# A change to a kernel

A Trainium2 kernel in Tile for eight cores. Each change is traced through the code before it is run; then its result is given, and at the end why.

## The inputs

From the reference program:

~~~python
kernel_name = 'mk_xattn_ffn_d1_seqx_r4_24dd10'
~~~

The reference program's inputs, by name, type and shape, before any split over the cores:

~~~text
x: bfloat16 [4, 512, 512]
ctx_512: bfloat16 [4, 512, 128]
L0_ffn_gate_w: bfloat16 [8, 512]
L0_ffn_w1: bfloat16 [8, 512, 352]
L0_ffn_w2: bfloat16 [8, 352, 512]
L0_ffn_w3: bfloat16 [8, 512, 352]
L0_ffn_sw1: bfloat16 [512, 352]
L0_ffn_sw2: bfloat16 [352, 512]
L0_ffn_sw3: bfloat16 [512, 352]
~~~

## The kernel

This version passes the check below.

~~~python
import concourse.bass as bass
import concourse.tile as tile
from concourse import mybir
from concourse.libnrt import PhysicalAddress, get_dma_mask_from_physical, logical_to_physical_core_id
BF = mybir.dt.bfloat16
F32 = mybir.dt.float32
I32 = mybir.dt.int32
U32 = mybir.dt.uint32
ACT = mybir.ActivationFunctionType
OP = mybir.AluOpType
PE, ACTE, DVE, POOL, SP = (mybir.EngineType.PE, mybir.EngineType.Activation, mybir.EngineType.DVE,
                           mybir.EngineType.Pool, mybir.EngineType.SP)
NB = 2
NG = 8
GJ = 4
D = 16
E = 512
T = 512
H = 352
NE = 8
NCH = 22
SCH = 3
def input_shard_spec():
    return {
        "x": (("core_a", "core_b"), "hbm", None),
        "ctx_512": (("core_a", "core_b"), None, None),
    }
def kernel(tc: tile.TileContext, ins: dict, outs: list) -> None:
    nc = tc.nc
    x, ctx = ins["x"], ins["ctx_512"]
    gate_w = ins["L0_ffn_gate_w"]
    w1, w3, w2 = ins["L0_ffn_w1"], ins["L0_ffn_w3"], ins["L0_ffn_w2"]
    sw1, sw3, sw2 = ins["L0_ffn_sw1"], ins["L0_ffn_sw3"], ins["L0_ffn_sw2"]
    out = outs[0]
    with (
        tc.sbuf_pool(name="const", bufs=1) as cp,
        tc.sbuf_pool(name="work", bufs=2) as wp,
        tc.sbuf_pool(name="pexp", bufs=3) as pp,
        tc.psum_pool(name="ps_s", bufs=2) as ps_s,
        tc.psum_pool(name="ps_m", bufs=1) as ps_m,
        tc.psum_pool(name="ps_h", bufs=2) as ps_h,
    ):
        x_sb = cp.tile([128, NB, E], BF, name="x_sb")
        c_sb = cp.tile([128, 4, 128], BF, name="c_sb")
        g_sb = cp.tile([8, E], BF, name="g_sb")
        xr = x[0].rearrange("(b p) e -> b p e", p=128)
        nc.sync.dma_start(out=x_sb[:, 0, :], in_=xr[0])
        nc.scalar.dma_start(out=c_sb[:], in_=ctx[0].rearrange("(c p) e -> p c e", p=128))
        nc.sync.dma_start(out=x_sb[:, 1, :], in_=xr[1])
        nc.sync.dma_start(out=g_sb[:], in_=gate_w[:, :])
        w1s = cp.tile([128, 4, NE * H + H], BF, name="w1s")
        w3s = cp.tile([128, 4, NE * H + H], BF, name="w3s")
        w2s = cp.tile([128, NCH + SCH, E], BF, name="w2s")
        w2f = w2.rearrange("e h d -> (e h) d").rearrange("(c p) d -> p c d", p=128)
        nc.sync.dma_start(out=w1s[:, :, NE * H:], in_=sw1.rearrange("(p c) h -> p c h", c=4))
        nc.sync.dma_start(out=w3s[:, :, NE * H:], in_=sw3.rearrange("(p c) h -> p c h", c=4))
        nc.sync.dma_start(out=w2s[:, NCH:NCH + 2, :], in_=sw2[0:256].rearrange("(c p) d -> p c d", p=128))
        nc.sync.dma_start(out=w2s[0:96, NCH + 2, :], in_=sw2[256:352])
        for e in range(NE):
            nc.sync.dma_start(out=w1s[:, :, e * H:(e + 1) * H], in_=w1[e].rearrange("(p c) h -> p c h", c=4))
            nc.sync.dma_start(out=w3s[:, :, e * H:(e + 1) * H], in_=w3[e].rearrange("(p c) h -> p c h", c=4))
            if e % 2 == 0:
                lo, hi = (e // 2) * 6, min((e // 2) * 6 + 6, NCH)
                nc.sync.dma_start(out=w2s[:, lo:hi, :], in_=w2f[:, lo:hi, :])
        ident = cp.tile([128, 128], BF, name="ident")
        nc.gpsimd.memset(ident[:], 1.0)
        nc.gpsimd.affine_select(out=ident[:], in_=ident[:], compare_op=OP.is_equal, fill=0.0,
                                base=0, pattern=[[-1, 128]], channel_multiplier=1)
        iota8 = cp.tile([128, 8], F32, name="iota8")
        nc.gpsimd.iota(iota8[:], pattern=[[1, 8]], base=0, channel_multiplier=0,
                       allow_small_or_imprecise_dtypes=True)
        kx = cp.tile([128, 4, NG, 32], BF, name="kx")
        nc.gpsimd.memset(kx[:, :, :, 16:32], 0.0)
        nc.gpsimd.memset(kx[:, :, :, 16:17], 1.0)
        nc.scalar.copy(kx[:, :, :, 0:16], c_sb[:].rearrange("p c (g d) -> p c g d", d=16))
        xq = cp.tile([128, NB, 2, 4, 4, 32], BF, name="xq")
        for b in range(NB):
            for G in range(2):
                nc.gpsimd.memset(xq[:, b, G, :, :, 16:32], 0.0)
        esel = cp.tile([128, NE, H], BF, name="esel")
        nc.gpsimd.memset(esel[:], 1.0)
        nc.gpsimd.affine_select(out=esel[:], in_=esel[:], compare_op=OP.is_equal, fill=0.0,
                                base=0, pattern=[[-1, NE], [0, H]], channel_multiplier=1)
        cpad = cp.tile([128, NB, 128], BF, name="cpad")
        nc.gpsimd.memset(cpad[:], 0.0)
        def rstd_of(var, tag):
            v = wp.tile([128, 1], F32, tag=tag + "v")
            vh = wp.tile([128, 1], F32, tag=tag + "vh")
            yi = wp.tile([128, 1], I32, tag=tag + "yi")
            a = wp.tile([128, 1], F32, tag=tag + "a")
            ys = [wp.tile([128, 1], F32, tag=tag + f"y{i}", name=f"{tag}y{i}") for i in range(3)]
            nc.vector.tensor_scalar(v[:], var, 1e-5, None, OP.add)
            nc.vector.tensor_scalar(vh[:], v[:], 0.5, None, OP.mult)
            nc.vector.tensor_scalar(yi[:], v[:].bitcast(I32), 1, None, OP.arith_shift_right)
            nc.vector.tensor_scalar(ys[0][:].bitcast(I32), yi[:], -1.0, float(0x5F3759DF), OP.mult, OP.add)
            y = ys[0]
            for i in (1, 2):
                nc.vector.tensor_scalar(a[:], y[:], y[:], vh[:], OP.mult, OP.mult)
                nc.vector.tensor_scalar(ys[i][:], a[:], 1.5, y[:], OP.subtract, OP.mult)
                y = ys[i]
            return y
        def layernorm(src, dsts, tag):
            st = wp.tile([128, 6], F32, tag=tag + "st")
            mv = wp.tile([128, 2], F32, tag=tag + "mv")
            nc.vector.bn_stats(st[:], src)
            nc.vector.bn_aggr(mv[:], st[:])
            r = rstd_of(mv[:, 1:2], tag)
            for dst, part in dsts:
                nc.vector.tensor_scalar(dst, part, mv[:, 0:1], r[:], OP.subtract, OP.mult)
        kT = cp.tile([128, 2, T], BF, name="kT")
        qT = cp.tile([128, NB, 2, 4, 128], BF, name="qT")
        ones = cp.tile([128, 1], BF, name="ones")
        nc.gpsimd.memset(ones[:], 1.0)
        def k_transposes():
            tp = ps_h.tile([128, 2, T], BF, tag="h", name="tpk")
            for G in range(2):
                for c in range(4):
                    nc.tensor.transpose(tp[:, G, c * 128:(c + 1) * 128], kx[:, c, G * 4:G * 4 + 4, :], ident[:])
            nc.scalar.copy(kT[:], tp[:])
        def q_norm(b):
            xv = x_sb[:, b, :].rearrange("p (G r i d) -> p G i r d", G=2, r=4, i=4)
            layernorm(x_sb[:, b, :], [(xq[:, b, G, :, :, 0:16], xv[:, G]) for G in range(2)], "n")
        def q_transposes(b, split):
            tp = ps_h.tile([128, 2, 4, 128], BF, tag="h", name="tpq")
            for G in range(2):
                for i in range(4):
                    nc.tensor.transpose(tp[:, G, i, :], xq[:, b, G, i].rearrange("p r d -> p (r d)"), ident[:])
            nc.vector.tensor_copy(qT[:, b], tp[:])
        K2_LIMIT = 182.0
        flag = cp.tile([1, 1], I32, name="flag")
        def guard_flag():
            sq = wp.tile([128, 32, 16], F32, tag="sq", bufs=1)
            k2 = wp.tile([128, 32], F32, tag="k2", bufs=1)
            km = wp.tile([128, 1], F32, tag="km", bufs=1)
            fl = wp.tile([128, 1], BF, tag="fl", bufs=1)
            nc.scalar.activation(sq[:], c_sb[:].rearrange("p c (g d) -> p (c g) d", d=16), ACT.Square)
            nc.vector.tensor_reduce(k2[:], sq[:], axis=mybir.AxisListType.X, op=OP.add)
            nc.vector.tensor_reduce(km[:], k2[:], axis=mybir.AxisListType.X, op=OP.max)
            nc.vector.tensor_scalar(fl[:], km[:], K2_LIMIT, None, OP.is_le)
            fp = ps_h.tile([1, 1], F32, tag="h", name="fp")
            nc.tensor.matmul(fp[:], lhsT=fl[:], rhs=ones[:], start=True, stop=True)
            nc.vector.tensor_copy(flag[:], fp[:])
            return nc.values_load(flag[0:1, 0:1], engines=[PE, DVE], min_val=0, max_val=128)
        def guard(b, safe_rows):
            with tc.If(safe_rows < 128):
                mx = wp.tile([128, 2, 4, 4], F32, tag="mx", bufs=1)
                for half in range(2):
                    for i in range(4):
                        for p in range(2):
                            s_ps = ps_s.tile([128, 2, T], F32, tag="s", name="g_ps")
                            for rr in range(2):
                                r0 = 32 * (2 * p + rr)
                                nc.tensor.matmul(s_ps[:, rr, :], lhsT=qT[r0:r0 + 32, b, half, i, :],
                                                 rhs=kT[r0:r0 + 32, half, :], start=True, stop=True)
                            nc.vector.tensor_reduce(mx[:, half, i, 2 * p:2 * p + 2], s_ps[:],
                                                    axis=mybir.AxisListType.X, op=OP.max)
                nc.vector.tensor_scalar(xq[:, b, :, :, :, 16], mx[:], -1.0, None, OP.mult)
                q_transposes(b, False)
        y1 = cp.tile([128, NB, E], F32, name="y1")
        tiles = [(b, half, i, p) for b in range(NB) for half in range(2) for i in range(4) for p in range(2)]
        s_of, p_of, o_of = {}, {}, {}
        def qk(j):
            b, half, i, p = tiles[j]
            s_of[j] = s_ps = ps_s.tile([128, 2, 4, 128], F32, tag="s", name="s_ps")
            for c in range(4):
                for rr in range(2):
                    r0 = 32 * (2 * p + rr)
                    nc.tensor.matmul(s_ps[:, rr, c, :],
                                     lhsT=kT[r0:r0 + 32, half, c * 128:(c + 1) * 128],
                                     rhs=qT[r0:r0 + 32, b, half, i, :],
                                     start=True, stop=True)
        def expo(j):
            p_of[j] = pe = pp.tile([128, 2, 4, 128], BF, tag="p", name="pe")
            nc.scalar.activation(pe[:], s_of.pop(j)[:], ACT.Exp, scale=0.25)
        def pv(j):
            b, half, i, p = tiles[j]
            if (i, p) == (0, 0):
                o_of[0] = ps_m.tile([128, 16, 17], F32, tag="o", name="o_ps")
            o_ps, pe = o_of[0], p_of.pop(j)
            for rr in range(2):
                for c in range(4):
                    nc.tensor.matmul(o_ps[:, (2 * p + rr) * 4 + i, :], lhsT=pe[:, rr, c, :],
                                     rhs=kx[:, c, half * 4 + 2 * p + rr, 0:17], start=(c == 0), stop=(c == 3))
            if (i, p) == (3, 1):
                r = wp.tile([128, 16], F32, tag="r")
                at = wp.tile([128, 16, D], F32, tag="at")
                nc.vector.reciprocal(r[:], o_ps[:, :, 16])
                nc.vector.tensor_tensor(at[:], o_ps[:, :, 0:16], r[:].unsqueeze(2).to_broadcast([128, 16, D]), OP.mult)
                sl = slice(half * 256, half * 256 + 256)
                nc.vector.tensor_tensor(y1[:, b, sl], at[:].rearrange("p h d -> p (h d)"), x_sb[:, b, sl], OP.add)
        gT = cp.tile([128, 4, 8], BF, name="gT")
        def gate_setup():
            tp = ps_h.tile([128, 4, 8], BF, tag="h", name="tpg")
            gr = g_sb[:].rearrange("e (p c) -> e c p", c=4)
            for c in range(4):
                nc.tensor.transpose(tp[:, c, :], gr[:, c, :], ident[0:8, 0:8])
            nc.vector.tensor_copy(gT[:], tp[:])
        x2T = cp.tile([128, NB, 4, 128], BF, name="x2T")
        cT = cp.tile([128, NB, 128], BF, name="cT")
        def route(b):
            xn2 = wp.tile([128, E], BF, tag="xn2")
            layernorm(y1[:, b, :], [(xn2[:], y1[:, b, :])], "m")
            yield
            xr2 = xn2[:].rearrange("p (d c) -> p c d", c=4)
            tp = ps_h.tile([128, 4, 128], BF, tag="h", name="tpx")
            for c in range(4):
                nc.tensor.transpose(tp[:, c, :], xr2[:, c, :], ident[:])
            nc.vector.tensor_copy(x2T[:, b], tp[:])
            yield
            lg = ps_h.tile([128, 8], F32, tag="h", name="lg")
            for c in range(4):
                nc.tensor.matmul(lg[:], lhsT=x2T[:, b, c, :], rhs=gT[:, c, :], start=(c == 0), stop=(c == 3))
            th = wp.tile([128, 8], F32, tag="th")
            s = wp.tile([128, 8], F32, tag="sg")
            m8 = wp.tile([128, 8], F32, tag="m8")
            i8 = wp.tile([128, 8], U32, tag="i8")
            idf = wp.tile([128, 2], F32, tag="idf")
            den = wp.tile([128, 1], F32, tag="den")
            rc = wp.tile([128, 1], F32, tag="rc")
            wk = wp.tile([128, 2], F32, tag="wk")
            e1 = wp.tile([128, 8], F32, tag="e1")
            e2 = wp.tile([128, 8], F32, tag="e2")
            nc.scalar.activation(th[:], lg[:], ACT.Tanh, scale=0.5)
            nc.vector.tensor_scalar(s[:], th[:], 0.5, 0.5, OP.mult, OP.add)
            nc.vector.max(m8[:], s[:])
            nc.vector.max_index(i8[:], m8[:], s[:])
            nc.vector.tensor_copy(idf[:], i8[:, 0:2])
            nc.vector.tensor_scalar(den[:], m8[:, 0:1], m8[:, 1:2], 1e-20, OP.add, OP.add)
            nc.vector.reciprocal(rc[:], den[:])
            nc.vector.tensor_scalar(wk[:], m8[:, 0:2], rc[:], 1.25, OP.mult, OP.mult)
            nc.vector.tensor_scalar(e1[:], iota8[:], idf[:, 0:1], wk[:, 0:1], OP.is_equal, OP.mult)
            nc.vector.tensor_scalar(e2[:], iota8[:], idf[:, 1:2], wk[:, 1:2], OP.is_equal, OP.mult)
            nc.vector.tensor_add(cpad[:, b, 0:8], e1[:], e2[:])
            yield
            tc_ps = ps_h.tile([128, 128], BF, tag="h", name="tc_ps")
            nc.tensor.transpose(tc_ps[:], cpad[:, b, :], ident[:])
            nc.vector.tensor_copy(cT[:, b], tc_ps[:])
        ob = cp.tile([128, NB, E], BF, name="ob")
        order = [NCH, NCH + 1, NCH + 2] + list(range(NCH))
        ef = esel[:].rearrange("p e h -> p (e h)")
        def ffn(b):
            y_ps = ps_m.tile([128, E], F32, tag="y", name="y_ps")
            hps, acts = {}, {}
            def up(n):
                ch = order[n]
                rows = 96 if ch == NCH + 2 else 128
                hs = slice(ch * 128, ch * 128 + rows)
                hps[n] = hp = ps_h.tile([128, 3, 128], F32, tag="h", name="hp")
                for i, w in enumerate((w1s, w3s)):
                    for c in range(4):
                        nc.tensor.matmul(hp[0:rows, i, :], lhsT=w[:, c, hs], rhs=x2T[:, b, c, :],
                                         start=(c == 0), stop=(c == 3))
                if ch < NCH:
                    nc.tensor.matmul(hp[:, 2, :], lhsT=ef[:, hs], rhs=cT[:, b, :], start=True, stop=True)
            def act(n):
                ch, hp = order[n], hps.pop(n)
                rows = 96 if ch == NCH + 2 else 128
                t = wp.tile([128, 128], F32, tag="t", bufs=3, name="t")
                m1 = wp.tile([128, 128], F32, tag="m1", bufs=3, name="m1")
                acts[n] = a = wp.tile([128, 128], BF, tag="a", bufs=4, name="a")
                nc.scalar.activation(t[0:rows], hp[0:rows, 0, :], ACT.Tanh, scale=0.5)
                nc.vector.scalar_tensor_tensor(m1[0:rows], t[0:rows], 1.0, hp[0:rows, 0, :], OP.add, OP.mult)
                if ch < NCH:
                    m2 = wp.tile([128, 128], F32, tag="m2", bufs=3, name="m2")
                    nc.vector.tensor_tensor(m2[:], m1[:], hp[:, 1, :], OP.mult)
                    nc.vector.tensor_tensor(a[:], m2[:], hp[:, 2, :], OP.mult)
                else:
                    nc.vector.scalar_tensor_tensor(a[0:rows], m1[0:rows], 0.5, hp[0:rows, 1, :], OP.mult, OP.mult)
            def down(n):
                ch, a = order[n], acts.pop(n)
                rows = 96 if ch == NCH + 2 else 128
                nc.tensor.matmul(y_ps[:], lhsT=a[0:rows], rhs=w2s[0:rows, ch, :],
                                 start=(n == 0), stop=(n == len(order) - 1))
            for n in range(len(order) + 2):
                if 0 <= n - 1 < len(order):
                    act(n - 1)
                if n < len(order):
                    up(n)
                if n >= 2:
                    down(n - 2)
                yield
            nc.vector.tensor_add(ob[:, b, :], y_ps[:], y1[:, b, :])
        every = cp.tile([128, 7, NB, E], BF, name="every")
        of = out[:, :, :].flatten_outer_dims().rearrange("(r b p) e -> b p r e", b=NB, p=128)
        def route_to_zero(arm):
            first = arm.logical - arm.logical % 8
            phys = [logical_to_physical_core_id(first + r, arm.node_id_4, trn_type="TRN2") for r in range(8)]
            return arm.logical % 8, [get_dma_mask_from_physical(p, phys[0]) for p in phys], phys[0]
        def send(cc, b):
            for arm in tc.SwitchCoreId([POOL, SP], n=512):
                rank, masks, zero = route_to_zero(arm)
                if rank:
                    pa = PhysicalAddress.from_phys(zero)
                    cc.remote_dma(every[:, rank - 1, b, :], ob[:, b, :], remote_sem=cc.sems[b],
                                  pid=pa.pnc, routing_id=pa.rid, dma_engine_mask=masks[rank])
                else:
                    nc.sync.dma_start(out=of[b, :, 0], in_=ob[:, b, :])
                    cc.wait_inc(cc.sems[b], sum(bin(m).count("1") for m in masks[1:]), acquire=[every[:, :, b, :]])
                    nc.sync.dma_start(out=of[b, :, 1:8], in_=every[:, :, b, :])
        def run(gen, n=10 ** 6):
            for _ in range(n):
                if next(gen, 0) == 0:
                    return
        with (
            tc.manual_schedule(engines={PE, ACTE, DVE}),
            tc.collective(replica_groups=[list(range(8))], shared_outs=[every[:]], sems=NB) as cc,
        ):
            warm = wp.tile([128, 1], F32, tag="warm", bufs=1)
            nc.scalar.activation(warm[:], ones[:], ACT.Exp)
            k_transposes()
            q_norm(0)
            q_transposes(0, True)
            safe_rows = guard_flag()
            guard(0, safe_rows)
            q_norm(1)
            q_transposes(1, True)
            gate_setup()
            guard(1, safe_rows)
            fill = {}
            r0, f0 = route(0), ffn(0)
            for j in (16, 19, 21, 24):
                fill[j] = lambda: run(r0, 1)
            for j in range(25, 32):
                fill[j] = lambda: run(f0, 1)
            qk(0)
            for j in range(32):
                expo(j)
                if j + 1 < 32:
                    qk(j + 1)
                if j:
                    pv(j - 1)
                if j in fill:
                    fill[j]()
            pv(31)
            r1, f1 = route(1), ffn(1)
            for _ in range(4):
                run(r1, 1)
                run(f0, 4)
            run(f0)
            cc.wait_entry_barrier(synchronizes=[every[:]])
            send(cc, 0)
            run(f1)
            send(cc, 1)
~~~

## The check

Each version is built for the chip and then run in the instruction-level simulator with its race detector on. The run must end, and the outputs must be finite and agree with the reference within bounds. A version can fail by a data race, a semaphore race, a deadlock, NaN or inf, wrong values, a read of memory that it has not written, or a refusal by the build. The simulator fills memory that was never written with NaN and refuses most reads of bytes that still belong to an earlier tile. Tile gives a tile its slot at its first write; tiles of one tag take their slots in the order in which the code first writes them, while other ready work may be reordered; a deadlock over slots is found when the kernel is built. The race detector takes semaphore waits and drains, with what follows from them, as order. Queue order serves between TensorE's matmuls and transposes, except in the row-tile case below; on another engine it does not order a compute instruction's write after an earlier compute instruction's read, whatever the distance. It also counts as data races, when nothing orders them, two engines on one PSUM bank and 32-partition quadrant, reads included; two matmuls from different row tiles of one tiling mode into one bank and quadrant; and two Pool instructions in which different Q7 cores both read or both write the same 16 partitions, the cores being counted from each operand's start partition. A wait on an engine's compute instruction covers its earlier compute instructions. Most reads of SBUF or PSUM bytes last written under another tensor's name are refused, padding included.

## Change 1, to the kernel above

~~~diff
--- before.py
+++ after.py
@@ -12,14 +12,14 @@
                            mybir.EngineType.Pool, mybir.EngineType.SP)
 NB = 2
 NG = 8
-GJ = 4
 D = 16
 E = 512
 T = 512
 H = 352
+HP = 384
 NE = 8
-NCH = 22
-SCH = 3
+CAP = 64
+NOV = 3
 def input_shard_spec():
     return {
         "x": (("core_a", "core_b"), "hbm", None),
@@ -48,41 +48,43 @@
         nc.scalar.dma_start(out=c_sb[:], in_=ctx[0].rearrange("(c p) e -> p c e", p=128))
         nc.sync.dma_start(out=x_sb[:, 1, :], in_=xr[1])
         nc.sync.dma_start(out=g_sb[:], in_=gate_w[:, :])
-        w1s = cp.tile([128, 4, NE * H + H], BF, name="w1s")
-        w3s = cp.tile([128, 4, NE * H + H], BF, name="w3s")
-        w2s = cp.tile([128, NCH + SCH, E], BF, name="w2s")
-        w2f = w2.rearrange("e h d -> (e h) d").rearrange("(c p) d -> p c d", p=128)
-        nc.sync.dma_start(out=w1s[:, :, NE * H:], in_=sw1.rearrange("(p c) h -> p c h", c=4))
-        nc.sync.dma_start(out=w3s[:, :, NE * H:], in_=sw3.rearrange("(p c) h -> p c h", c=4))
-        nc.sync.dma_start(out=w2s[:, NCH:NCH + 2, :], in_=sw2[0:256].rearrange("(c p) d -> p c d", p=128))
-        nc.sync.dma_start(out=w2s[0:96, NCH + 2, :], in_=sw2[256:352])
-        for e in range(NE):
-            nc.sync.dma_start(out=w1s[:, :, e * H:(e + 1) * H], in_=w1[e].rearrange("(p c) h -> p c h", c=4))
-            nc.sync.dma_start(out=w3s[:, :, e * H:(e + 1) * H], in_=w3[e].rearrange("(p c) h -> p c h", c=4))
-            if e % 2 == 0:
-                lo, hi = (e // 2) * 6, min((e // 2) * 6 + 6, NCH)
-                nc.sync.dma_start(out=w2s[:, lo:hi, :], in_=w2f[:, lo:hi, :])
+        w1s = cp.tile([128, 4, (NE + 1) * HP], BF, name="w1s")
+        w3s = cp.tile([128, 4, (NE + 1) * HP], BF, name="w3s")
+        w2s = cp.tile([128, NE + 1, 3, E], BF, name="w2s")
+        for e in (NE, *range(NE)):
+            a1, a3, a2 = (sw1, sw3, sw2) if e == NE else (w1[e], w3[e], w2[e])
+            nc.sync.dma_start(out=w1s[:, :, e * HP:e * HP + H], in_=a1.rearrange("(p c) h -> p c h", c=4))
+            nc.sync.dma_start(out=w3s[:, :, e * HP:e * HP + H], in_=a3.rearrange("(p c) h -> p c h", c=4))
+            nc.sync.dma_start(out=w2s[:, e, 0:2, :], in_=a2[0:256].rearrange("(c p) d -> p c d", p=128))
+            nc.sync.dma_start(out=w2s[0:96, e, 2, :], in_=a2[256:352])
+        ones = cp.tile([128, 128], BF, name="ones")
+        nc.gpsimd.memset(ones[:], 1.0)
         ident = cp.tile([128, 128], BF, name="ident")
-        nc.gpsimd.memset(ident[:], 1.0)
-        nc.gpsimd.affine_select(out=ident[:], in_=ident[:], compare_op=OP.is_equal, fill=0.0,
+        nc.gpsimd.affine_select(out=ident[:], in_=ones[:], compare_op=OP.is_equal, fill=0.0,
                                 base=0, pattern=[[-1, 128]], channel_multiplier=1)
-        iota8 = cp.tile([128, 8], F32, name="iota8")
-        nc.gpsimd.iota(iota8[:], pattern=[[1, 8]], base=0, channel_multiplier=0,
-                       allow_small_or_imprecise_dtypes=True)
         kx = cp.tile([128, 4, NG, 32], BF, name="kx")
         nc.gpsimd.memset(kx[:, :, :, 16:32], 0.0)
         nc.gpsimd.memset(kx[:, :, :, 16:17], 1.0)
-        nc.scalar.copy(kx[:, :, :, 0:16], c_sb[:].rearrange("p c (g d) -> p c g d", d=16))
+        nc.vector.tensor_copy(kx[:, :, :, 0:16], c_sb[:].rearrange("p c (g d) -> p c g d", d=16))
         xq = cp.tile([128, NB, 2, 4, 4, 32], BF, name="xq")
-        for b in range(NB):
+        for G in range(2):
+            nc.gpsimd.memset(xq[:, 0, G, :, :, 16:32], 0.0)
+        def late_constants():
             for G in range(2):
-                nc.gpsimd.memset(xq[:, b, G, :, :, 16:32], 0.0)
-        esel = cp.tile([128, NE, H], BF, name="esel")
-        nc.gpsimd.memset(esel[:], 1.0)
-        nc.gpsimd.affine_select(out=esel[:], in_=esel[:], compare_op=OP.is_equal, fill=0.0,
-                                base=0, pattern=[[-1, NE], [0, H]], channel_multiplier=1)
-        cpad = cp.tile([128, NB, 128], BF, name="cpad")
-        nc.gpsimd.memset(cpad[:], 0.0)
+                nc.gpsimd.memset(xq[:, 1, G, :, :, 16:32], 0.0)
+            nc.gpsimd.iota(iota8[:], pattern=[[1, 8]], base=0, channel_multiplier=0,
+                           allow_small_or_imprecise_dtypes=True)
+            nc.gpsimd.iota(slots[:], pattern=[[1, CAP]], base=1, channel_multiplier=0,
+                           allow_small_or_imprecise_dtypes=True)
+            nc.gpsimd.affine_select(out=tri[:], in_=ones[:], compare_op=OP.is_ge, fill=0.0,
+                                    base=0, pattern=[[1, 128]], channel_multiplier=-1)
+            nc.gpsimd.memset(ovp[:], 0.0)
+            for w in (w1s, w3s):
+                nc.gpsimd.memset(w[:].rearrange("p c (e h) -> p c e h", h=HP)[:, :, :, H:HP], 0.0)
+        iota8 = cp.tile([128, 8], F32, name="iota8")
+        slots = cp.tile([128, CAP], BF, name="slots")
+        tri = cp.tile([128, 128], BF, name="tri")
+        ovp = cp.tile([128, NB, 4, 16], F32, name="ovp")
         def rstd_of(var, tag):
             v = wp.tile([128, 1], F32, tag=tag + "v")
             vh = wp.tile([128, 1], F32, tag=tag + "vh")
@@ -90,8 +92,8 @@
             a = wp.tile([128, 1], F32, tag=tag + "a")
             ys = [wp.tile([128, 1], F32, tag=tag + f"y{i}", name=f"{tag}y{i}") for i in range(3)]
             nc.vector.tensor_scalar(v[:], var, 1e-5, None, OP.add)
+            nc.vector.tensor_scalar(yi[:], v[:].bitcast(I32), 1, None, OP.arith_shift_right)
             nc.vector.tensor_scalar(vh[:], v[:], 0.5, None, OP.mult)
-            nc.vector.tensor_scalar(yi[:], v[:].bitcast(I32), 1, None, OP.arith_shift_right)
             nc.vector.tensor_scalar(ys[0][:].bitcast(I32), yi[:], -1.0, float(0x5F3759DF), OP.mult, OP.add)
             y = ys[0]
             for i in (1, 2):
@@ -109,40 +111,44 @@
                 nc.vector.tensor_scalar(dst, part, mv[:, 0:1], r[:], OP.subtract, OP.mult)
         kT = cp.tile([128, 2, T], BF, name="kT")
         qT = cp.tile([128, NB, 2, 4, 128], BF, name="qT")
-        ones = cp.tile([128, 1], BF, name="ones")
-        nc.gpsimd.memset(ones[:], 1.0)
         def k_transposes():
-            tp = ps_h.tile([128, 2, T], BF, tag="h", name="tpk")
             for G in range(2):
+                tp = ps_h.tile([128, T], BF, tag="h", name="tpk")
                 for c in range(4):
-                    nc.tensor.transpose(tp[:, G, c * 128:(c + 1) * 128], kx[:, c, G * 4:G * 4 + 4, :], ident[:])
-            nc.scalar.copy(kT[:], tp[:])
+                    nc.tensor.transpose(tp[:, c * 128:(c + 1) * 128], kx[:, c, G * 4:G * 4 + 4, :], ident[:])
+                nc.scalar.copy(kT[:, G], tp[:])
         def q_norm(b):
             xv = x_sb[:, b, :].rearrange("p (G r i d) -> p G i r d", G=2, r=4, i=4)
             layernorm(x_sb[:, b, :], [(xq[:, b, G, :, :, 0:16], xv[:, G]) for G in range(2)], "n")
         def q_transposes(b, split):
-            tp = ps_h.tile([128, 2, 4, 128], BF, tag="h", name="tpq")
             for G in range(2):
+                tp = ps_h.tile([128, 4, 128], BF, tag="h", name="tpq")
                 for i in range(4):
-                    nc.tensor.transpose(tp[:, G, i, :], xq[:, b, G, i].rearrange("p r d -> p (r d)"), ident[:])
-            nc.vector.tensor_copy(qT[:, b], tp[:])
+                    nc.tensor.transpose(tp[:, i, :], xq[:, b, G, i].rearrange("p r d -> p (r d)"), ident[:])
+                (nc.scalar.copy if split and G else nc.vector.tensor_copy)(qT[:, b, G], tp[:])
         K2_LIMIT = 182.0
         flag = cp.tile([1, 1], I32, name="flag")
+        safe = []
         def guard_flag():
             sq = wp.tile([128, 32, 16], F32, tag="sq", bufs=1)
-            k2 = wp.tile([128, 32], F32, tag="k2", bufs=1)
-            km = wp.tile([128, 1], F32, tag="km", bufs=1)
-            fl = wp.tile([128, 1], BF, tag="fl", bufs=1)
-            nc.scalar.activation(sq[:], c_sb[:].rearrange("p c (g d) -> p (c g) d", d=16), ACT.Square)
-            nc.vector.tensor_reduce(k2[:], sq[:], axis=mybir.AxisListType.X, op=OP.add)
-            nc.vector.tensor_reduce(km[:], k2[:], axis=mybir.AxisListType.X, op=OP.max)
-            nc.vector.tensor_scalar(fl[:], km[:], K2_LIMIT, None, OP.is_le)
-            fp = ps_h.tile([1, 1], F32, tag="h", name="fp")
-            nc.tensor.matmul(fp[:], lhsT=fl[:], rhs=ones[:], start=True, stop=True)
-            nc.vector.tensor_copy(flag[:], fp[:])
-            return nc.values_load(flag[0:1, 0:1], engines=[PE, DVE], min_val=0, max_val=128)
-        def guard(b, safe_rows):
-            with tc.If(safe_rows < 128):
+            mt = wp.tile([128, 32], F32, tag="mt", bufs=1)
+            fl = wp.tile([128, 32], BF, tag="fl", bufs=1)
+            cv = c_sb[:].rearrange("p c (g d) -> p (c g) d", d=16)
+            nc.gpsimd.tensor_tensor(sq[:], cv, cv, OP.mult)
+            w = 8
+            while w > 1:
+                nc.gpsimd.tensor_tensor(sq[:, :, 0:w], sq[:, :, 0:w], sq[:, :, w:2 * w], OP.add)
+                w //= 2
+            nc.gpsimd.tensor_tensor(mt[:], sq[:, :, 0], sq[:, :, 1], OP.add)
+            nc.gpsimd.tensor_scalar(fl[:], mt[:], K2_LIMIT, None, OP.is_le)
+            yield
+            fp = ps_h.tile([1, 32], F32, tag="h", name="fp")
+            nc.tensor.matmul(fp[:], lhsT=ones[:, 0:1], rhs=fl[:], start=True, stop=True)
+            nc.vector.tensor_reduce(flag[:], fp[:], axis=mybir.AxisListType.X, op=OP.add)
+            safe.append(nc.values_load(flag[0:1, 0:1], engines=[PE, DVE], min_val=0, max_val=4096,
+                                       skip_runtime_bounds_check_because="it counts among 128 * 32"))
+        def guard(b):
+            with tc.If(safe[0] < 4096):
                 mx = wp.tile([128, 2, 4, 4], F32, tag="mx", bufs=1)
                 for half in range(2):
                     for i in range(4):
@@ -175,8 +181,8 @@
         def pv(j):
             b, half, i, p = tiles[j]
             if (i, p) == (0, 0):
-                o_of[0] = ps_m.tile([128, 16, 17], F32, tag="o", name="o_ps")
-            o_ps, pe = o_of[0], p_of.pop(j)
+                o_of[0] = ps_m.tile([128, 512], F32, tag="o", name="o_ps")
+            o_ps, pe = o_of[0][:, 0:272].rearrange("p (h d) -> p h d", d=17), p_of.pop(j)
             for rr in range(2):
                 for c in range(4):
                     nc.tensor.matmul(o_ps[:, (2 * p + rr) * 4 + i, :], lhsT=pe[:, rr, c, :],
@@ -195,21 +201,46 @@
             for c in range(4):
                 nc.tensor.transpose(tp[:, c, :], gr[:, c, :], ident[0:8, 0:8])
             nc.vector.tensor_copy(gT[:], tp[:])
-        x2T = cp.tile([128, NB, 4, 128], BF, name="x2T")
-        cT = cp.tile([128, NB, 128], BF, name="cT")
-        def route(b):
+        ob = cp.tile([128, NB, E], BF, name="ob")
+        def block(b):
+            n_alloc = [0, 0]
+            def bank(shape, dt, name):
+                n_alloc[0] += 1
+                if b and n_alloc[0] % 2:
+                    big = ps_s.tile([128, 2, 4, 128], F32, tag="s", name=name)
+                    flat = big[:, 0].rearrange("p c q -> p (c q)")
+                    if dt == BF:
+                        flat = flat.bitcast(BF)
+                else:
+                    flat = ps_h.tile([128, 512 if dt == F32 else 1024], dt, tag="h", name=name)[:]
+                n = 1
+                for s in shape:
+                    n *= s
+                flat = flat[:, 0:n]
+                if len(shape) == 2:
+                    return flat.rearrange("p (a b) -> p a b", b=shape[1])
+                if len(shape) == 3:
+                    return flat.rearrange("p (a b c) -> p a b c", b=shape[1], c=shape[2])
+                return flat
+            def ybank(name):
+                n_alloc[1] += 1
+                return ps_m.tile([128, E], F32, tag="o" if b and n_alloc[1] % 2 else "y", name=name)
+            evac = nc.scalar.copy if b else nc.vector.tensor_copy
             xn2 = wp.tile([128, E], BF, tag="xn2")
             layernorm(y1[:, b, :], [(xn2[:], y1[:, b, :])], "m")
-            yield
-            xr2 = xn2[:].rearrange("p (d c) -> p c d", c=4)
-            tp = ps_h.tile([128, 4, 128], BF, tag="h", name="tpx")
+            xs2 = xn2[:].rearrange("p (d c) -> p c d", c=4)
+            yield
+            yield
+            yield
+            x2T = wp.tile([128, 4, 128], BF, tag="x2T")
+            tp = bank([4, 128], BF, "tpx")
             for c in range(4):
-                nc.tensor.transpose(tp[:, c, :], xr2[:, c, :], ident[:])
-            nc.vector.tensor_copy(x2T[:, b], tp[:])
-            yield
-            lg = ps_h.tile([128, 8], F32, tag="h", name="lg")
+                nc.tensor.transpose(tp[:, c, :], xs2[:, c, :], ident[:])
+            evac(x2T[:], tp)
+            yield
+            lg = bank([8], F32, "lg")
             for c in range(4):
-                nc.tensor.matmul(lg[:], lhsT=x2T[:, b, c, :], rhs=gT[:, c, :], start=(c == 0), stop=(c == 3))
+                nc.tensor.matmul(lg, lhsT=x2T[:, c, :], rhs=gT[:, c, :], start=(c == 0), stop=(c == 3))
             th = wp.tile([128, 8], F32, tag="th")
             s = wp.tile([128, 8], F32, tag="sg")
             m8 = wp.tile([128, 8], F32, tag="m8")
@@ -218,68 +249,181 @@
             den = wp.tile([128, 1], F32, tag="den")
             rc = wp.tile([128, 1], F32, tag="rc")
             wk = wp.tile([128, 2], F32, tag="wk")
-            e1 = wp.tile([128, 8], F32, tag="e1")
             e2 = wp.tile([128, 8], F32, tag="e2")
-            nc.scalar.activation(th[:], lg[:], ACT.Tanh, scale=0.5)
+            em = wp.tile([128, 8], BF, tag="em")
+            c1 = wp.tile([128, 8], F32, tag="c1")
+            cw = wp.tile([128, 8], F32, tag="cw")
+            nc.scalar.activation(th[:], lg, ACT.Tanh, scale=0.5)
             nc.vector.tensor_scalar(s[:], th[:], 0.5, 0.5, OP.mult, OP.add)
             nc.vector.max(m8[:], s[:])
             nc.vector.max_index(i8[:], m8[:], s[:])
             nc.vector.tensor_copy(idf[:], i8[:, 0:2])
+            nc.vector.tensor_scalar(e2[:], iota8[:], idf[:, 1:2], None, OP.is_equal)
+            nc.vector.scalar_tensor_tensor(em[:], iota8[:], idf[:, 0:1], e2[:], OP.is_equal, OP.add)
             nc.vector.tensor_scalar(den[:], m8[:, 0:1], m8[:, 1:2], 1e-20, OP.add, OP.add)
             nc.vector.reciprocal(rc[:], den[:])
             nc.vector.tensor_scalar(wk[:], m8[:, 0:2], rc[:], 1.25, OP.mult, OP.mult)
-            nc.vector.tensor_scalar(e1[:], iota8[:], idf[:, 0:1], wk[:, 0:1], OP.is_equal, OP.mult)
-            nc.vector.tensor_scalar(e2[:], iota8[:], idf[:, 1:2], wk[:, 1:2], OP.is_equal, OP.mult)
-            nc.vector.tensor_add(cpad[:, b, 0:8], e1[:], e2[:])
-            yield
-            tc_ps = ps_h.tile([128, 128], BF, tag="h", name="tc_ps")
-            nc.tensor.transpose(tc_ps[:], cpad[:, b, :], ident[:])
-            nc.vector.tensor_copy(cT[:, b], tc_ps[:])
-        ob = cp.tile([128, NB, E], BF, name="ob")
-        order = [NCH, NCH + 1, NCH + 2] + list(range(NCH))
-        ef = esel[:].rearrange("p e h -> p (e h)")
-        def ffn(b):
-            y_ps = ps_m.tile([128, E], F32, tag="y", name="y_ps")
-            hps, acts = {}, {}
-            def up(n):
-                ch = order[n]
-                rows = 96 if ch == NCH + 2 else 128
-                hs = slice(ch * 128, ch * 128 + rows)
-                hps[n] = hp = ps_h.tile([128, 3, 128], F32, tag="h", name="hp")
-                for i, w in enumerate((w1s, w3s)):
+            nc.vector.tensor_scalar(c1[:], e2[:], wk[:, 1:2], None, OP.mult)
+            nc.vector.tensor_scalar(cw[:], iota8[:], idf[:, 0:1], wk[:, 0:1], OP.is_equal, OP.mult)
+            nc.gpsimd.tensor_tensor(cw[:], cw[:], c1[:], OP.add)
+            hps = {}
+            def up(key, w, rhs, e, chunks=range(3)):
+                hp = bank([2, len(chunks), w], F32, "hp")
+                for i, ws in enumerate((w1s, w3s)):
+                    for k, hc in enumerate(chunks):
+                        for c in range(4):
+                            col = bass.ds(e * HP + hc * 128, 128) if not isinstance(e, int) else \
+                                slice(e * HP + hc * 128, e * HP + hc * 128 + 128)
+                            nc.tensor.matmul(hp[:, i, k, :], lhsT=ws[:, c, col], rhs=rhs(c),
+                                             start=(c == 0), stop=(c == 3))
+                hps[key] = hp
+            def act(key):
+                hp = hps.pop(key)
+                n, w = hp.shape[2], hp.shape[3]
+                t = wp.tile([128, 3, CAP], F32, tag="t", bufs=3, name="t")
+                m1 = wp.tile([128, 3, CAP], F32, tag="m1", bufs=3, name="m1")
+                a = wp.tile([128, 3, CAP], BF, tag="a", bufs=6, name="a")
+                t, m1, a = [v[:].rearrange("p k w -> p (k w)")[:, 0:n * w].rearrange("p (k w) -> p k w", w=w)
+                            for v in (t, m1, a)]
+                nc.scalar.activation(t, hp[:, 0], ACT.Tanh, scale=0.5)
+                nc.vector.scalar_tensor_tensor(m1, t, 1.0, hp[:, 0], OP.add, OP.mult)
+                nc.vector.tensor_tensor(a, m1, hp[:, 1], OP.mult)
+                return a
+            sh = []
+            up("s0", 128, lambda c: x2T[:, c, :], NE, [0])
+            yield
+            sh.append(act("s0"))
+            up("s1", 128, lambda c: x2T[:, c, :], NE, [1])
+            yield
+            pc = bank([2, 8], F32, "pc")
+            nc.tensor.matmul(pc[:, 0, :], lhsT=tri[:], rhs=em[:], start=True, stop=True)
+            nc.tensor.matmul(pc[:, 1, :], lhsT=ones[:], rhs=em[:], start=True, stop=True)
+            q1 = wp.tile([128, 8], BF, tag="q1")
+            cnt = wp.tile([128, 8], F32, tag="cnt")
+            P = wp.tile([128, NE, CAP], BF, tag="P")
+            Pw = wp.tile([128, NE, CAP], BF, tag="Pw")
+            nc.vector.tensor_tensor(q1[:], pc[:, 0, :], em[:], OP.mult)
+            for hf in range(2):
+                sl = slice(4 * hf, 4 * hf + 4)
+                nc.vector.tensor_tensor(P[:, sl], q1[:, sl].unsqueeze(2).to_broadcast([128, 4, CAP]),
+                                        slots[:].unsqueeze(1).to_broadcast([128, 4, CAP]), OP.is_equal)
+            nc.vector.tensor_copy(cnt[:], pc[:, 1, :])
+            nc.gpsimd.tensor_tensor(Pw[:], P[:], cw[:].unsqueeze(2).to_broadcast([128, NE, CAP]), OP.mult)
+            sh.append(act("s1"))
+            up("s2", 128, lambda c: x2T[:, c, :], NE, [2])
+            yield
+            ov = ovp[:, b]
+            acc = wp.tile([128, 3 * NOV + 1, 8], F32, tag="acc")
+            q2 = wp.tile([128, 8], F32, tag="q2")
+            oi = wp.tile([1, 4], I32, tag="oi")
+            nc.gpsimd.tensor_scalar(acc[:, 3 * NOV], cnt[:], float(CAP), None, OP.is_gt)
+            nc.gpsimd.tensor_copy(ov[:, 0, 9:16], acc[:, 3 * NOV, 0:7])
+            for k, d in enumerate((1, 2, 4)):
+                nc.gpsimd.tensor_tensor(ov[:, k + 1, 8:16], ov[:, k, 8:16], ov[:, k, 8 - d:16 - d], OP.add)
+            nc.gpsimd.tensor_scalar(q2[:], q1[:], float(CAP), None, OP.subtract)
+            for k in range(NOV):
+                sel = wp.tile([128, 8], F32, tag=f"sel{k}")
+                nc.gpsimd.tensor_scalar(sel[:], ov[:, 3, 8:16], float(k), None, OP.is_equal)
+                nc.gpsimd.tensor_tensor(sel[:], sel[:], acc[:, 3 * NOV], OP.mult)
+                nc.gpsimd.tensor_tensor(acc[:, k], sel[:], q2[:], OP.mult)
+                nc.gpsimd.tensor_tensor(acc[:, NOV + k], sel[:], cw[:], OP.mult)
+                nc.gpsimd.tensor_tensor(acc[:, 2 * NOV + k], sel[:], iota8[:], OP.mult)
+            for w in (4, 2, 1):
+                nc.gpsimd.tensor_tensor(acc[:, :, 0:w], acc[:, :, 0:w], acc[:, :, w:2 * w], OP.add)
+            nc.gpsimd.tensor_copy(oi[:], acc[0:1, 2 * NOV:3 * NOV + 1, 0])
+            def gather(p):
+                gp = bank([4, 128], F32, "gp")
+                for c in range(4):
+                    nc.tensor.matmul(gp[:, c, :], lhsT=xs2[:, c, :],
+                                     rhs=P[:, 2 * p:2 * p + 2, :].rearrange("p e j -> p (e j)"),
+                                     start=True, stop=True)
+                xp = wp.tile([128, 4, 2, CAP], BF, tag="xp", bufs=3, name="xp")
+                evac(xp[:].rearrange("p c e j -> p c (e j)"), gp)
+                return xp
+            ysh = ybank("ysh")
+            def sdown(k):
+                rows = 96 if k == 2 else 128
+                nc.tensor.matmul(ysh[:], lhsT=sh[k][0:rows, 0, :], rhs=w2s[0:rows, NE, k, :],
+                                 start=(k == 0), stop=(k == 2))
+            xps = {0: gather(0)}
+            sdown(0)
+            sdown(1)
+            yield
+            sh.append(act("s2"))
+            xps[1] = gather(1)
+            yield
+            y2 = wp.tile([128, E], F32, tag="y2")
+            acts, ysb = {}, {}
+            wT = wp.tile([128, 4, 128], BF, tag="wT")
+            def down(p):
+                ys = ybank("ys")
+                for hc in range(3):
+                    rows = 96 if hc == 2 else 128
+                    for k in range(2):
+                        nc.tensor.matmul(ys[64 * k:64 * k + 64, :], lhsT=acts[2 * p + k][0:rows, hc, :],
+                                         rhs=w2s[0:rows, 2 * p + k, hc, :], start=(hc == 0), stop=(hc == 2))
+                ysb[p] = o = wp.tile([128, E], BF, tag="ysb", bufs=4, name="ysb")
+                evac(o[:], ys[:])
+            def wtrans():
+                tw = bank([4, 128], BF, "tw")
+                for p in range(4):
+                    nc.tensor.transpose(tw[:, p, :], Pw[:, 2 * p:2 * p + 2, :].rearrange("p e j -> p (e j)"), ident[:])
+                evac(wT[:], tw)
+            for p in range(4):
+                up(2 * p, CAP, lambda c: xps[p][:, c, 0, :], 2 * p)
+                if p == 0:
+                    sdown(2)
+                    nc.vector.scalar_tensor_tensor(y2[:], ysh[:], 0.5, y1[:, b, :], OP.mult, OP.add)
+                yield
+                acts[2 * p] = act(2 * p)
+                if 1 <= p < 3:
+                    xps[p + 1] = gather(p + 1)
+                up(2 * p + 1, CAP, lambda c: xps[p][:, c, 1, :], 2 * p + 1)
+                if p == 1:
+                    wtrans()
+                if p:
+                    down(p - 1)
+                yield
+                acts[2 * p + 1] = act(2 * p + 1)
+            yield
+            down(3)
+            vals = nc.values_load_multi_w_load_instructions(
+                oi[0:1, 0:4], engines=[PE, ACTE, DVE], min_val=0, max_val=7,
+                skip_runtime_bounds_check_because="sums of an expert index or of at most three ones")[1]
+            yield
+            for k in range(NOV):
+                with tc.If(vals[3] > k):
+                    sk, ck = acc[:, k, 0:1], acc[:, NOV + k, 0:1]
+                    Pk = wp.tile([128, CAP], BF, tag="Pk", name="Pk")
+                    Pwk = wp.tile([128, CAP], BF, tag="Pwk", name="Pwk")
+                    nc.vector.tensor_scalar(Pk[:], slots[:], sk, None, OP.is_equal)
+                    nc.vector.tensor_scalar(Pwk[:], slots[:], sk, ck, OP.is_equal, OP.mult)
+                    gp = bank([4, CAP], F32, "gpk")
                     for c in range(4):
-                        nc.tensor.matmul(hp[0:rows, i, :], lhsT=w[:, c, hs], rhs=x2T[:, b, c, :],
-                                         start=(c == 0), stop=(c == 3))
-                if ch < NCH:
-                    nc.tensor.matmul(hp[:, 2, :], lhsT=ef[:, hs], rhs=cT[:, b, :], start=True, stop=True)
-            def act(n):
-                ch, hp = order[n], hps.pop(n)
-                rows = 96 if ch == NCH + 2 else 128
-                t = wp.tile([128, 128], F32, tag="t", bufs=3, name="t")
-                m1 = wp.tile([128, 128], F32, tag="m1", bufs=3, name="m1")
-                acts[n] = a = wp.tile([128, 128], BF, tag="a", bufs=4, name="a")
-                nc.scalar.activation(t[0:rows], hp[0:rows, 0, :], ACT.Tanh, scale=0.5)
-                nc.vector.scalar_tensor_tensor(m1[0:rows], t[0:rows], 1.0, hp[0:rows, 0, :], OP.add, OP.mult)
-                if ch < NCH:
-                    m2 = wp.tile([128, 128], F32, tag="m2", bufs=3, name="m2")
-                    nc.vector.tensor_tensor(m2[:], m1[:], hp[:, 1, :], OP.mult)
-                    nc.vector.tensor_tensor(a[:], m2[:], hp[:, 2, :], OP.mult)
-                else:
-                    nc.vector.scalar_tensor_tensor(a[0:rows], m1[0:rows], 0.5, hp[0:rows, 1, :], OP.mult, OP.mult)
-            def down(n):
-                ch, a = order[n], acts.pop(n)
-                rows = 96 if ch == NCH + 2 else 128
-                nc.tensor.matmul(y_ps[:], lhsT=a[0:rows], rhs=w2s[0:rows, ch, :],
-                                 start=(n == 0), stop=(n == len(order) - 1))
-            for n in range(len(order) + 2):
-                if 0 <= n - 1 < len(order):
-                    act(n - 1)
-                if n < len(order):
-                    up(n)
-                if n >= 2:
-                    down(n - 2)
-                yield
-            nc.vector.tensor_add(ob[:, b, :], y_ps[:], y1[:, b, :])
+                        nc.tensor.matmul(gp[:, c, :], lhsT=xs2[:, c, :], rhs=Pk[:], start=True, stop=True)
+                    xk = wp.tile([128, 4, CAP], BF, tag="xk", name="xk")
+                    nc.vector.tensor_copy(xk[:], gp)
+                    tw = bank([128], BF, "twk")
+                    nc.tensor.transpose(tw[0:CAP], Pwk[:], ident[:])
+                    wk_T = wp.tile([CAP, 128], BF, tag="wkT", name="wkT")
+                    nc.scalar.copy(wk_T[:], tw[0:CAP])
+                    up("o", CAP, lambda c: xk[:, c, :], vals[k])
+                    a = act("o")
+                    ys = ybank("ysk")
+                    for hc in range(3):
+                        rows = 96 if hc == 2 else 128
+                        nc.tensor.matmul(ys[0:CAP, :], lhsT=a[0:rows, hc, :],
+                                         rhs=w2s[0:rows, bass.ds(vals[k], 1), hc, :].rearrange("p o d -> p (o d)"),
+                                         start=(hc == 0), stop=(hc == 2))
+                    yk = wp.tile([CAP, E], BF, tag="yk", name="yk")
+                    nc.scalar.copy(yk[:], ys[0:CAP, :])
+                    yo = ybank("yo")
+                    nc.tensor.matmul(yo[:], lhsT=wk_T[:], rhs=yk[:], start=True, stop=True)
+                    nc.vector.tensor_add(y2[:], yo[:], y2[:])
+            yf = ybank("yf")
+            for p in range(4):
+                nc.tensor.matmul(yf[:], lhsT=wT[:, p, :], rhs=ysb[p][:], start=(p == 0), stop=(p == 3))
+            nc.vector.tensor_add(ob[:, b, :], yf[:], y2[:])
         every = cp.tile([128, 7, NB, E], BF, name="every")
         of = out[:, :, :].flatten_outer_dims().rearrange("(r b p) e -> b p r e", b=NB, p=128)
         def route_to_zero(arm):
@@ -306,22 +450,21 @@
             tc.collective(replica_groups=[list(range(8))], shared_outs=[every[:]], sems=NB) as cc,
         ):
             warm = wp.tile([128, 1], F32, tag="warm", bufs=1)
-            nc.scalar.activation(warm[:], ones[:], ACT.Exp)
+            nc.scalar.activation(warm[:], ones[:, 0:1], ACT.Exp)
+            gf = guard_flag()
+            run(gf, 1)
+            late_constants()
             k_transposes()
             q_norm(0)
             q_transposes(0, True)
-            safe_rows = guard_flag()
-            guard(0, safe_rows)
-            q_norm(1)
-            q_transposes(1, True)
-            gate_setup()
-            guard(1, safe_rows)
-            fill = {}
-            r0, f0 = route(0), ffn(0)
-            for j in (16, 19, 21, 24):
-                fill[j] = lambda: run(r0, 1)
-            for j in range(25, 32):
-                fill[j] = lambda: run(f0, 1)
+            run(gf)
+            guard(0)
+            g0, g1 = block(0), block(1)
+            fill = {j: (lambda: run(g0, 1)) for j in range(17, 32)}
+            fill[1] = lambda: q_norm(1)
+            fill[5] = lambda: q_transposes(1, False)
+            fill[6] = gate_setup
+            fill[10] = lambda: guard(1)
             qk(0)
             for j in range(32):
                 expo(j)
@@ -332,12 +475,11 @@
                 if j in fill:
                     fill[j]()
             pv(31)
-            r1, f1 = route(1), ffn(1)
-            for _ in range(4):
-                run(r1, 1)
-                run(f0, 4)
-            run(f0)
+            for _ in range(5):
+                run(g1, 1)
+                run(g0, 1)
+            run(g0)
             cc.wait_entry_barrier(synchronizes=[every[:]])
             send(cc, 0)
-            run(f1)
+            run(g1)
             send(cc, 1)
~~~

### Trace

**Step 1. The diff in order.**
- Constants: `HP = 384`, `CAP = 64`, `NOV = 3`; `NCH`, `SCH`, `GJ` go.
- Weights: 384-column blocks per expert, `w2s` as [128, 9, 3, 512].
- Constants on Pool: `ones` [128,128], `slots`, `tri`, `ovp`, and column pads of `w1s`/`w3s`, partly moved into `late_constants`.
- `rstd_of`: two lines swapped.
- k and q transposes: one `h` tile per G.
- Guard: squares and sums on Pool, a count of 4096, a DVE reduce into `flag`.
- `pv`: `o` is a full bank viewed as 16×17.
- `route`/`ffn` become `block(b)`: compaction to 64 slots, overflow under `tc.If`; tags `h`, `s`, `o`, `y`.
- Main loop: new fills; `guard(1)` moves to j=10.

**Step 2. Weights and pads.** Expert e fills columns 384e to 384e+351. The memset on `[:, :, :, H:HP]` fills 352..383 of every block. `up` chunk 2 reads 256..383, all written. Down takes `rows = 96` for chunk 2, matching `w2s[0:96, e, 2, :]`. The three arrays take 27648 bytes per partition each, far from the limit. No leftover `NCH`, `ef` or `cT` is used in the printed lines.

**Step 3. Guard count.** `sq` is folded with w = 8, 4, 2, then columns 0 and 1 are added: 16 terms. `fl` is 0 or 1; the ones matmul gives [1,32], and reducing over X gives [1,1]. A safe input gives 128·32 = 4096, and the `If` tests `< 4096`. Does the builder object to `tensor_reduce` add from PSUM into I32 `flag`? The sum is of small integers, exact in fp32 arithmetic. The Trainium skill's int32 refusal on the scalar-operand page concerns the instruction that reads the accumulator. The builder's own rule for an I32 reduce output is not visible; some risk remains.

**Step 4. Constants before use.** `late_constants()` runs after every tile it names exists. `iota8`, `slots`, `tri` and `ovp` are written before `block` is first advanced at j=17. `xq[:, 1, ..., 16:32]` is zeroed before `q_norm(1)` at j=1. `tri` keeps j − p ≥ 0, so `pc[:, 0]` is an inclusive count per expert.

**Step 5. `guard(1)` inside the attention loop.** At j=10 `expo(10)` and `qk(11)` have been issued. Tag `s` has two slots: s(10), released by `expo(10)`, and s(11), released by `expo(11)`, which stands after the `If`. Can sixteen `g_ps` tiles get by? Slots come from a free pool: the first takes s(10)'s slot, its reduce frees it, and a later one can take it again. ACT is not in this `If`, so `expo(11)` can go ahead of it and free s(11)'s slot. `qk(12)` then takes a freed slot. Outside the guard, `qT[:, 1]` is first used at `qk(16)`.

**Step 6. Routing numbers.** `em` is the two-hot expert mask; `q1` is position 1..128 or 0, exact in bf16. `P` compares with slots 1..64, so 0 and >64 match nothing. Overflow: 256 assignments, more than 64 per expert, at most three experts; `NOV = 3` agrees. `ov[:, 0, 9:16]` holds flags shifted by one, then shifts of 1, 2, 4 read columns 7, 6, 4 upward; columns 0..8 of the first row are zero, as are 0..7 of the later rows. The result is an exclusive prefix. `acc[:, k]` sums `q1 - 64` for the chosen expert, 1..64 for overflow tokens and at most 0 otherwise. `oi` takes rows 6..9: three expert indices and the count. Experts are at most 7, and a missing k gives 0.

**Step 7. Scale.** `a` = h1·(tanh+1)·h3 is twice SiLU times h3. The shared part is multiplied by 0.5 in `y2`; the experts carry 1.25, the earlier factor. These agree.

**Step 8. Shapes and PSUM rules.** hp is [2,1,128] (256 fp32) or [2,3,64] (384 fp32), one bank. Groups in it finish one after another, so a later `start` clears only bits. For b=1 half the banks are the first half of an `s` tile, 512 fp32 or 1024 bf16. `tw` holds 512 bf16 transposed values. The pools take 4 + 2 + 2 = 8 banks. Each DVE instruction has one PSUM tensor. Pool touches only SBUF: `cnt` is a DVE copy and `q1` a DVE product. All Pool operands start at partition 0, so the cores agree.

**Step 9. Down.** `ys[0:64]` and `ys[64:128]` open groups together in one bank. Do their `start` flags clash? The Trainium skill's PSUM page makes the zero region bank × written quadrants, so quadrants 0–1 and 2–3 are independent. Both matmuls begin at row 0: different column tiles, not row tiles. In `qk` and the guard, differing row tiles write different banks.

**Step 10. Slots of `h`.** Trips of g0: at step 5 `lg` is consumed and s0 held; at step 7 s1 held plus `pc`, both read before `up("s2")`; at step 8 s2 plus gather; at step 13 hp3 plus `wtrans`. Two suffice. g0 takes steps 1–15 at j=17..31, then 16–20 beside g1's 1–5. In those, g1 uses `s` for `tpx`, `h` for `lg` (read at once), then `s` for s0, which stays held. So no `h` tile of g1 stays behind while g0 finishes.

**Step 11. Other tags.** `a`, six buffers: at step 13 three live. `xp`, three: xp1 and xp2 at most. `ysb`, four: exactly g0's four until `yf`; g1 reaches its first only after g0 ends. `y`: `ysh` is read at step 10, before `down(0)` at step 13. g1's `ysh` on `o` comes after `pv(31)` and the read of `o_ps`. Work tags with two buffers serve two blocks.

**Step 12. Overflow bodies.** `vals` is loaded on PE, ACT and DVE, the engines of the body. `bass.ds(e * HP + hc * 128, 128)` ends at most at 3072 of 3456. `twk` transposes [128,64] into partitions 0..63; `wk_T`, `yk` and `ys[0:CAP]` agree. `y2` is only updated by addition, so a skipped body leaves it valid. `ysb` rows of empty slots are zeros from zero gathers, so nothing unwritten enters `yf`.

**Step 13. Weighing.** No certain fault was met. Possible ones are a builder check on the I32 reduce or dynamic operands, then slots around `guard(1)`. The riskiest new access is `g_ps` beside s(11); `expo(11)`, on ACT and so outside the `If`, can free it first. The forecast is a pass.

Verdict before the run: it passes the check (chance of passing: 77 in 100).

### Result

The version was refused by the build.

~~~text
ValueError: Not accumulating in float32! This might be a precision bug. Fix or silence `with nc.allow_low_precision(reason=...):`
~~~

## Trying a fix

The message says that a sum is accumulated into something other than float32; it names no line. Step 3 of the trace asked about the line at fault but left it as a risk. The change makes `guard_flag` run `nc.vector.tensor_reduce(flag[:], fp[:], ..., op=OP.add)`, and `flag` is a [1, 1] tile of I32. Before the change both steps were legal: the add reduce wrote F32 `k2`, and `tensor_copy` alone wrote `flag`. That the sum, at most 4096, is exact does not satisfy the builder. A repair can reduce the 32 counts into an F32 tile and convert afterwards, since the `If` compares the loaded value with the integer 4096. The remaining `tensor_reduce` calls take a max into F32 `mx`, so this is the only printed add reduce with a narrow or integer output.

~~~diff
--- before.py
+++ after.py
@@ -145,5 +145,7 @@
             fp = ps_h.tile([1, 32], F32, tag="h", name="fp")
             nc.tensor.matmul(fp[:], lhsT=ones[:, 0:1], rhs=fl[:], start=True, stop=True)
-            nc.vector.tensor_reduce(flag[:], fp[:], axis=mybir.AxisListType.X, op=OP.add)
+            fs = wp.tile([1, 1], F32, tag="fs", bufs=1)
+            nc.vector.tensor_reduce(fs[:], fp[:], axis=mybir.AxisListType.X, op=OP.add)
+            nc.vector.tensor_copy(flag[:], fs[:])
             safe.append(nc.values_load(flag[0:1, 0:1], engines=[PE, DVE], min_val=0, max_val=4096,
                                        skip_runtime_bounds_check_because="it counts among 128 * 32"))
~~~

The add reduce now writes F32, and the copy to I32 is the kind of conversion the earlier version used, exact for counts up to 4096. The new tile has its own tag and takes four bytes of payload per partition, so space and slots are not threatened. The refusal came early in the build, so the dynamic weight slices, the `If` bodies and the slots around `guard(1)` are still untested. Those make up most of the remaining risk. Chance of passing: 66 in 100.

The patched version passed the check.

The run confirms the patch for this check: the add now writes the F32 tile `fs`, and a copy fills `flag`. The patched version was not run on a chip. The dynamic weight slices and the slots around `guard(1)`, which the forecast doubted, passed with it. The cost is one more VectorE instruction and a tile; no part of the change's purpose is given up.

## Why change 1 failed

The deciding rule is the builder's, known here from the message alone: a `tensor_reduce` add has to have a float32 result, unless the code silences the rule with `nc.allow_low_precision(reason=...)`. It goes by dtype and not by the values, so counts that an integer holds exactly are refused as well.

Before the change, the matmul summed into the F32 PSUM tile `fp`, and the copy into `flag` accumulated nothing. That split of summing and converting protected the line.

On a chip. The build refuses this version, so no program exists and nothing reaches a chip.

The trace in hindsight. Step 3 met the fault and did not decide it. It asked the right question, whether the builder objects to an add reduce into I32 `flag`, and then left it open: "The builder's own rule for an I32 reduce output is not visible". Yet the check names a refusal by the build among the ways to fail. The step leaned on the exactness of the sum, which such a dtype check need not consider. The code showed the contrast: the removed add reduce wrote an F32 tile, and `flag` was reached only by `tensor_copy`.

Step 13 ranked this as one possible risk and forecast a pass. Its other two suspicions, dynamic operands and slots around `guard(1)`, stand in lines that the patched version keeps, so neither fails this check. The recounts in steps 2, 6, 8 and 12 hold: 27648 bytes, at most three overflowing experts (4·65 = 260 > 256), eight banks, column 3072.

To carry over. When a change makes a `tensor_reduce` add write a tile that is not float32, expect the builder to refuse it, however exact the sum is. Reduce into a float32 tile and convert with a copy, or silence the rule with `nc.allow_low_precision(reason=...)` where the reason holds.
